# A change to a kernel

A Trainium2 kernel in raw Bass. Each change is traced through the code before it is run; then its result is given, and at the end why.

## The inputs

From the reference program:

~~~python
kernel_name = 'mk_gnn_preln_d4_gnn_r8_5c6352'
~~~

The reference program's inputs, by name, type and shape:

~~~text
x: float32 [3750, 256]
src: int32 [63750]
dst: int32 [63750]
edge_attr_64: float32 [63750, 64]
edge_type_8: int32 [63750]
L0_gnn_conv_weights: float32 [8, 4, 256, 64]
L0_gnn_attn_l: float32 [8, 4, 64]
L0_gnn_attn_r: float32 [8, 4, 64]
L0_gnn_h_bias: float32 [256]
L1_gnn_W: float32 [256, 10]
L1_gnn_bias: float32 [10]
L1_gnn_cluster_emb: float32 [10, 256]
L2_gnn_eps: float32 []
L2_gnn_ee_w1: float32 [64, 256]
L2_gnn_ee_b1: float32 [256]
L2_gnn_ee_w2: float32 [256, 256]
L2_gnn_ee_b2: float32 [256]
L2_gnn_w1: float32 [256, 1024]
L2_gnn_b1: float32 [1024]
L2_gnn_g1: float32 [1024]
L2_gnn_be1: float32 [1024]
L2_gnn_w2: float32 [1024, 1024]
L2_gnn_b2: float32 [1024]
L2_gnn_g2: float32 [1024]
L2_gnn_be2: float32 [1024]
L2_gnn_w3: float32 [1024, 256]
L2_gnn_b3: float32 [256]
L2_gnn_bn_g: float32 [256]
L2_gnn_bn_b: float32 [256]
L3_gnn_gamma: float32 [256]
L3_gnn_beta: float32 [256]
L3_gnn_W_l: float32 [256, 256]
L3_gnn_b_l: float32 [256]
L3_gnn_W_r: float32 [256, 256]
~~~

## The kernel

This version passes the check below. Parts that the changes do not touch are left out, as marked.

~~~python
from contextlib import ExitStack
import concourse.bass as bass
from concourse import mybir
P = 128
F32 = mybir.dt.float32
BF16 = mybir.dt.bfloat16
I32 = mybir.dt.int32
ALU = mybir.AluOpType
ACT = mybir.ActivationFunctionType
AX = mybir.AxisListType.X
DVE = mybir.EngineType.DVE
PE = mybir.EngineType.PE
BIG = 1e30
LN_EPS = 1e-5
class Steps:
    def __init__(self, eng, sem):
        self.eng, self.sem, self.n, self.u, self.per = eng, sem, 0, None, 0
    def __call__(self, ins):
        self.n += 1
        ins.then_inc(self.sem, 1)
        self.eng.wait_ge(self.sem, self.n if self.u is None else self.u * self.per + self.n)
    def enter(self, u, per):
        self.u, self.per, self.first = u, per, self.n
    def leave(self, trips):
        assert self.n - self.first == self.per, (self.n - self.first, self.per)
        self.n, self.u = self.first + trips * self.per, None
def gnn(nc, x, src, dst, edge_attr, edge_type, conv_w, attn_l, attn_r, h_bias, gcn_w, gcn_b, cluster,
# ... lines 28 to 42 left out
    T = LB * LT
    IT = T // 10
    IL = IT // 2
# ... lines 46 to 48 left out
    assert D == 2 * P and R * D == 2048 and NT % 2 == 0 and AW >= N + P and T * P >= E and EFULL == T - 2
    RW = D + H
    NB = 20
    NS = T // NB
    HB_ = H * NB
    assert NS * NB == T and R * RW * 2 + 4096 <= 8256
# ... lines 55 to 58 left out
    TR = T - 1
# ... lines 60 to 63 left out
    rel_d = nc.dram_tensor("rel_d", (T * P,), BF16).ap()
    key_d = nc.dram_tensor("key_d", (T * P,), F32).ap()
    xb_d = nc.dram_tensor("xb_d", (NPAD, D), F32).ap()
    with ExitStack() as ctx:
# ... lines 68 to 74 left out
        SL = sb("SL", [P, 10, D])
# ... lines 76 to 82 left out
        VAL = sb("VAL", [P, T], BF16)
        IDENT = sb("IDENT", [P, P])
        IOTA = sb("IOTA", [P, P])
        IOTP = sb("IOTP", [P, 2])
# ... lines 87 to 111 left out
        HSF = HS.rearrange("p a n -> p (a n)")
        XF = X[:, :, :].rearrange("p t n -> p (t n)")
        SLF = SL[:, :, :].rearrange("p a n -> p (a n)")
# ... lines 115 to 122 left out
        DI, SI, TI = (SLF[0:LT, 512 * i:512 * i + 512].bitcast(I32) for i in range(3))
        DF, SF = (SLF[0:LT, 1536 + 512 * i:2048 + 512 * i] for i in range(2))
        RELF = SLF[0:LT, 0:512]
        TM = HSF[:, 0:T * R].rearrange("p (t r) -> p t r", r=R)
        OHT = HSF[:, 4000:5280].bitcast(BF16).rearrange("p (h q e) -> p h q e", h=2, q=2)
        ELS = HSF[:, 6560:6560 + NT * RH].rearrange("p (t r) -> p t r", r=RH)
        CONT = SLF[0:HB_, 0:1614].bitcast(BF16)[:, 0:NS * (P + 1)].rearrange("p (b e) -> p b e", b=NS)
        HB = SLF[:, 1664:1664 + D]
        EXT = SLF[:, 1920:1920 + 2 * NB * (H + 1)].rearrange("p (i k c) -> p i k c", i=2, k=NB)
        SEL = SLF[0:HB_, 2120:2504].rearrange("p (c n) -> p c n", c=3)
        ET = XF[:, 0:HB_]
        FS, MX, GX = (XF[0:HB_, 128 + P * i:256 + P * i] for i in range(3))
        ARG, EXS = XF[0:HB_, 512:513 + P], XF[0:HB_, 704:705 + P]
        SFR, SBR, KF4, KB4 = (XF[0:1, 896 + 128 * i:896 + 128 * i + H * (NB + 1)] for i in range(4))
        CFB = XF[0:1, 1408:1408 + 2 * HB_].rearrange("o (i n) -> o i n", i=2)
        FOLLOWS, FOLLOWED, JOINS = (XF[0:1, 1600 + 264 * i:1864 + 264 * i].bitcast(BF16)[:, 0:NS * (NB + 1)]
# ... lines 139 to 147 stand in the diff
        KEY, MULT = XF[:, 2560:2560 + T], XF[:, 3060:3060 + T]
        KEYT = HSF[0:LT, 6816:7328]
        SAME = XF[:, 3560:3688].bitcast(BF16).rearrange("p (i n) -> p i n", i=2)
        BROW = OHB[0:1, 320:320 + T]
# ... lines 152 to 158 stand in the diff
        ERB = SA[:, 3200:3200 + (NT + 1) * 3 * RH // 2].bitcast(BF16)
        AW_ = SA[:, 3072:3200].rearrange("p (c n) -> p c n", c=2)
        JR, WR, KR, LR = (BG[0:1, 512 * i:512 * i + T + 1] for i in range(4))
        HTR = BG[:, 15360:15872].rearrange("p (i c n) -> p i c n", i=2, c=2)
        HT1 = BG[:, 0:NT * D].rearrange("p (i c n) -> p i c n", i=NT, c=2)
        CSR = AL[:, D:2 * D].rearrange("p (c n) -> p c n", c=2)
        OH = OHB[:, :].rearrange("p (k n) -> p k n", k=10)
        EA = [XF[:, 3688 + 256 * i:3944 + 256 * i].rearrange("p (k n) -> p k n", k=4) for i in range(3)]
        EAT = [XF[0:ED + 1, 4456 + 512 * i:4968 + 512 * i].rearrange("p (k n) -> p k n", k=4) for i in range(2)]
        HM = [XF[:, 5480 + 1024 * i:6504 + 1024 * i].rearrange("p (k n) -> p k n", k=4) for i in range(2)]
        FIRST = BG[0:LT, 3584:3584 + LB * NPAD // 2].bitcast(BF16).rearrange("p (b n) -> p b n", b=LB)
        OWN, OWNR = (BG[0:LT, 11264 + LB * K * i:11264 + LB * K * (i + 1)].rearrange("p (b k) -> p b k", b=LB)
# ... lines 171 to 181 left out
        W2S = BG[:, 4864:13056].rearrange("p (c n) -> p c n", c=KH)
        W3S = BG[:, 13056:15104].rearrange("p (c n) -> p c n", c=KH)
        STRS = [SLF[0:K, 0:20 * P], BG[0:K, 10240:10240 + 10 * P]]
        ZR = AL[:, :].rearrange("p (i n) -> p i n", i=2)
        H1T = SLF[:, 0:2048].rearrange("p (i c n) -> p i c n", i=2, c=KH)
        HIN = OHB[:, 0:512].rearrange("p (i c n) -> p i c n", i=2, c=2)
        H2R = OHB[:, 512:1024].rearrange("p (i n) -> p i n", i=2)
        WRAW = AG[:, 1, 0:1024].rearrange("p (w o n) -> p w o n", w=2, o=2)
        WLR = AG[:, 1, 1024:2048].rearrange("p (w c n) -> p w c n", w=2, c=2)
        BLR = AG[:, 1, 2048:2304]
        GMR, BTR = BG[:, 15104:15360], OHB[:, 1024:1280]
        HR = SLF[:, 2048:2560].rearrange("p (i n) -> p i n", i=2)
# ... lines 194 to 201 stand in the diff
        VBK = OHB[0:K3, 0:512]
        REST = OHB[:, :].rearrange("p (t n) -> p t n", t=5)
        SPLIT3 = BG[:, 2048:13568].bitcast(BF16).rearrange("p (t a n) -> p t a n", t=NT, a=3)
        def slots(*places):
            return [v[:, o:o + 512].bitcast(BF16) for v, o in places]
        AR = [slots(*((BG, 512 * k) for k in range(7))),
              slots(*((AL, 512 * k) for k in range(4)), *((BG, 13568 + 512 * k) for k in range(3))),
              slots(*((SUMS[:, 2, :], 2304 + 512 * k) for k in range(2)), *((AL, 512 * k) for k in range(4)),
                    (SUMS[:, 2, :], 3328))]
        NR = 7
        GROUPS = [(1024 * g, min(1024, 512 + N - 1024 * g)) for g in range(-(-AD // 1024))]
        S = {}
        def s(name):
            if name not in S:
                S[name] = sem(name)
            return S[name]
        PSF = PS[:, :, :].rearrange("p a n -> p (a n)")
        SUM_AT = [PSF[:, 1024 * i + P:1024 * i + 6 * P] for i in range(3)]
        KEY_AT = [PSF[:, 1024 * i:1024 * i + P] for i in range(3)]
# ... lines 221 to 245 left out
        def mine(eng, ins, name, value):
            ins.then_inc(s(name), 1)
            eng.wait_ge(s(name), value)
        def pairs(eng, step=None, per=0):
            assert NJ % 3 == 0
            first = step.n if step else 0
            with eng.Fori(0, NJ // 3) as w:
                for b in range(3):
                    if step:
                        step.enter(3 * w + b, per)
                    yield 3 * w + b
                    if step:
                        assert step.n - first == per
# ... lines 259 to 264 stand in the diff
            return ap.broadcast_to(shape)
        def rows(d, t):
            return d[bass.ds(t * P, P), :]
        block = ctx.enter_context(nc.Block())
        @block.sync
        def _(sp):
            def load(dst_ap, src_ap, name):
                sp.dma_start(dst_ap, src_ap).then_inc(s(name), 16)
            def row(ap, n):
                return ap.partition_broadcast(n)
            sp.wait_ge(s("edge_pads"), 4)
            for a, t in ((dst, DI), (src, SI), (edge_type, TI)):
# ... lines 277 to 289 left out
            sp.wait_ge(s("x_tail_zero"), 1)
# ... lines 291 to 296 left out
            with nc.allow_non_contiguous_dma(reason="small weight columns"):
# ... lines 298 to 302 left out
                load(GB[:, :], row(gcn_b, P), "small_in")
                load(B2C, ee_b2.rearrange("(c p) -> p c", p=P), "small_in")
                load(B1C, ee_b1.rearrange("(c p) -> p c", p=P), "small_in")
                load(SC2, eps.partition_broadcast(P), "small_in")
                for c in range(2):
                    load(ZR[:, 0, c * K:(c + 1) * K], cluster.rearrange("k (c p) -> c p k", p=P)[c], "small_in")
                for i, a in enumerate((g1, be1, g2, be2)):
                    load(COL8[:, i, :], a.rearrange("(c p) -> p c", p=P), "small_in")
            sp.wait_ge(s("dve_mark"), DVE_MARKS["relq_ready"])
            load(rel_d.rearrange("(b t e) -> t b e", b=LB, e=P), RELQ.rearrange("t (b e) -> t b e", b=LB), "rel_out")
            load(key_d.rearrange("(b t e) -> t b e", b=LB, e=P), KEYT.rearrange("t (b e) -> t b e", b=LB), "key_out")
            sp.wait_ge(s("n0_tp"), NT)
# ... lines 315 to 325 stand in the diff
                    sp.wait_ge(s("ea_used"), v - 2)
                n = min(4, EFULL - 4 * v)
                load(EA[v % 3][:, 0:n, :], edge_attr[4 * v * P:(4 * v + n) * P, :].rearrange("(k p) f -> p k f", p=P),
                     f"ea_in{v % 3}")
                if n < 4:
                    load(EA[v % 3][0:ETAIL, n, :], edge_attr[EFULL * P:E, :], f"ea_in{v % 3}")
            def x_back(t0, t1, name):
                load(X[:, t0:t1, :], xb_d[t0 * P:t1 * P, :].rearrange("(t p) d -> p t d", p=P), name)
            sp.wait_ge(s("ex_ps"), NS)
            x_back(0, SOFT_TILES, "x_back0")
            sp.wait_ge(s("dve_mark"), DVE_MARKS["loop_done"])
            x_back(SOFT_TILES, NT, "x_back1")
            def adjacency(p, g, t):
                n, (c0, w) = adj(p, g, t), GROUPS[g]
                if n >= NR:
                    sp.wait_ge(s("a_used"), n - NR + 1)
# ... lines 342 to 348 left out
            for k in range(4):
                sp.wait_ge(a_set[k], 16 * len(range(k, TR, 4)))
            sp.wait_ge(s("dve_mark"), DVE_MARKS["y_ready"])
            adjacency_from(0, 0, every)
            adjacency_from(1, 0, NR)
            sp.wait_ge(s("a_used"), every)
            load(W1S, w1.rearrange("(c p) n -> p c n", p=P), "mlp_in")
            for q in range(NT // 5):
                adjacency_from(1, max(NR, 5 * q - 5), 5 * q)
                sp.wait_ge(s("n2_hr"), 5 * q + 5)
# ... lines 359 to 372 left out
            for c, used in ((5, 24), (6, 26), (7, 29)):
                sp.wait_ge(s("a_used"), 2 * every - NT + used)
                w2_rows(c)
            sp.wait_ge(s("a_used"), 2 * every)
            sp.wait_ge(s("mlp_in"), 16)
            load(W3S, w3.rearrange("(c p) n -> p c n", p=P), "mlp_in")
            for i in range(2):
                sp.wait_ge(s(f"h2_out{i}"), 16 * 3)
            for j in pairs(sp):
                for i in range(2):
                    sp.wait_ge(s(f"h2r_free{i}"), j + 1)
                    load(H2R[:, i, :], rows(h2_d, 2 * j + i), f"h2r_in{i}")
# ... lines 385 to 387 left out
            assert {adj(2, 0, t) % NR for t in range(3)} == {0, 1, NR - 1}
            adjacency_from(2, 0, 3)
            for i in range(2):
                sp.wait_ge(s(f"m_y{i}"), NJ)
            adjacency_from(2, 3, every)
            for q in range(NT // 5):
                sp.wait_ge(s("o_ready"), 5 * q + 5)
# ... lines 395 to 397 left out
            sp.wait_ge(s("out"), 16 * (NT // 5 + 1))
            for i in range(2):
                sp.wait_ge(s(f"stage_out{i}"), 16 * NJ)
        @block.gpsimd
        def _(pool):
# ... lines 403 to 408 left out
            pool.iota(IOTP[:, :], pattern=[[P, 2]], base=0, channel_multiplier=1,
# ... lines 410 to 414 left out
            for t in range(NT):
                pool.dma_start(rows(a_d, t).rearrange("p (a n) -> p a n", a=2),
                               bc(ZRO.unsqueeze(1), [P, 2, AD // 2])).then_inc(s("a_zero"), 16)
# ... lines 418 to 426 left out
            def scatter(t):
                pool.indirect_dma_start(
                    a_d.rearrange("n (w o) -> (n w) o", o=1), bass.IndirectOffsetOnAxis(ap=IDXS[:, t:t + 1], axis=0),
                    VAL[:, t:t + 1], None,
                ).then_inc(a_set[t % 4], 16)
            def gather(t):
                if t >= 3 * NB:
                    pool.wait_ge(s("agg_ps"), t - 3 * NB + 1 + 20)
                pool.indirect_dma_start(
                    RING[:, t // NB % 3, t % NB, :], None, feat_d.rearrange("n (r d) -> (n r) d", r=R),
                    bass.IndirectOffsetOnAxis(ap=IDXST[:, t:t + 1], axis=0),
                ).then_inc(rows_in[t // NB % 3], 16)
            pool.wait_ge(s("x_biased"), 1)
# ... lines 440 to 458 stand in the diff
        def _(act):
            step = Steps(act, s("act_steps"))
            def rstd(l):
                act.wait_ge(s("norm_stats"), l + 1)
                act.activation(RS[:, :], MV[:, :, 1], ACT.Sqrt, bias=EPSC[:, 0:1]).then_inc(s("norm_sqrt"), 1)
                act.wait_ge(s("norm_scale"), l + 1)
            def norm_row(l, t):
                act.activation(ring(t), X[:, t, :], ACT.Relu, scale=RS[:, t:t + 1],
                               bias=NBI[:, t:t + 1]).then_inc(s(f"n{l}_hr"), 1)
            rstd(0)
            for t in range(NT):
                if t >= 10:
# ... lines 471 to 475 left out
            for t in range(NT):
# ... lines 477 to 487 left out
                act.dma_start(rows(feat_d, t), STAGE[:, i, :, :].rearrange("p r n -> p (r n)")).then_inc(s(f"stage_out{i}"), 16)
# ... lines 489 to 491 left out
            act.activation(SUMS[:, :, :].rearrange("p a n -> p (a n)"), bc(EPSC[:, 0:1], [P, 5 * AW]), ACT.Copy,
# ... lines 493 to 545 left out
            for g in range(NG):
                v = slice(GT * g, GT * (g + 1))
# ... lines 548 to 575 left out
            for q in range(NT // 5):
                v = slice(5 * q, 5 * q + 5)
# ... lines 578 to 608 left out
            def rows_first(p):
                act.wait_ge(s("l3_d"), 7 * p + 2)
                for i in range(2):
                    xt = X[:, bass.ds(2 * p + i, 1), :].rearrange("p a d -> p (a d)")
# ... lines 613 to 620 left out
            def rows_part(p, a):
                act.wait_ge(s("l3_d"), 7 * p + 5 + a)
                act.activation(PART[a][:, bass.ds(2 * p * D, 2 * D)], HR[:, :, :].rearrange("p i n -> p (i n)"),
# ... lines 624 to 629 left out
            def dense_pair(j, more, behind):
# ... lines 631 to 642 left out
                if more:
# ... lines 644 to 646 left out
                if more:
# ... lines 648 to 652 left out
            with act.Fori(0, NJ - 2) as w:
# ... lines 654 to 670 left out
        def _(pe):
            def turn(out_ap, in_ap, k):
                return pe.transpose(out_ap, in_ap, IDENT[0:k, 0:k])
            pe.sem_inc(s("agg_ps"), 20)
            pe.wait_ge(s("const_ready"), 3)
            pe.wait_ge(s("dve_mark"), DVE_MARKS["prep_ready"])
            for bank, a in enumerate((RELF, SF, STF, TF)):
                for b in range(LB):
                    last = turn(PS[:, bank, b * LT:(b + 1) * LT], a[:, b * P:(b + 1) * P], LT)
            for bank, q in ((4, 0), (5, 2)):
                for b in range(LB):
                    last = turn(PS[0:1, bank, b * LT:(b + 1) * LT], QC[:, q, b:b + 1], LT)
            for bank, e in ((6, 0), (7, P - 1)):
                for b in range(LB):
                    last = turn(PS[0:1, bank, b * LT:(b + 1) * LT], DF[:, b * P + e:b * P + e + 1], LT)
            last.then_inc(s("prep_t"), 1)
            pe.wait_ge(s("prep_used"), 1)
            def turn_ring(l, t):
# ... lines 689 to 692 left out
                turn(PS[:, bank, 0:P], ring(t)[:, 0:P], P)
                turn(PS[:, bank, P:D], ring(t)[:, P:D], P).then_inc(s(f"n{l}_tp"), 1)
# ... lines 695 to 702 left out
                        last = pe.matmul(PS[:, 4 + v // 8, (v % 8) * 2 * RH:(v % 8 + 1) * 2 * RH],
                                         HT[:, c, v * P:(v + 1) * P], AW_[:, c, :], start=(c == 0), stop=(c == 1))
                    if v % 8 == 7 or v == NT - 1:
                        last.then_inc(s("elr_ps"), 1)
            pe.wait_ge(s("elr_done"), 2 * 4)
            for c in range(2):
                last = pe.matmul(PS[:, 6, 0:K], CSR[:, c, :], GW[:, c, :], start=(c == 0), stop=(c == 1))
            last.then_inc(s("pe_mark"), 1)
            def table_part(t, q):
                pe.wait_ge(s("tab_free"), 4 * t + q + 1)
                for c in range(2):
                    last = pe.matmul(PS[:, 4 + q, :], HT[:, c, t * P:(t + 1) * P], WALL[:, c, q * 512:(q + 1) * 512],
# ... lines 715 to 721 stand in the diff
                    q = qs[5 * h + k]
                    pe.matmul(o, OHT[:, h, 0, k * P:(k + 1) * P], ERB[:, bass.ds(q, 3 * RH)], start=True, stop=False)
                    last = pe.matmul(o, OHT[:, h, 1, k * P:(k + 1) * P], ERB[:, bass.ds(q + 3 * RH, 3 * RH)],
                                     start=False, stop=True)
                last.then_inc(s("er_ps"), 1)
            pe.wait_ge(s("dve_mark"), DVE_MARKS["base_row"])
            pe.matmul(PS[:, 3, 0:T], ONES[0:1, :], BROW, start=True, stop=True).then_inc(s("pe_mark"), 1)
            halves = 0
            for n in range(4 * NT):
                table_part(n // 4, n % 4)
                if halves * 4 * NT <= n * 2 * IT:
                    u, h = halves // 2, halves % 2
# ... lines 734 to 739 left out
            assert halves == 2 * IT
            def soft_turn(b):
                pe.wait_ge(s("e_in"), b + 1)
                turn(PS_E, ET, P).then_inc(s("e_ps"), 1)
# ... lines 744 to 750 left out
            def soft_carry(b):
                pe.wait_ge(s("carry"), b + 1)
                for i in range(2):
                    last = turn(PS_CARRY[:, i:i + 1], CFB[:, i, :], 1)
                last.then_inc(s("carry_ps"), 1)
            def soft_back(b):
                pe.wait_ge(s("e_exp"), b + 1)
                turn(PS_EX, EXS[:, 0:P], HB_)
                pe.matmul(PS_RESC[:, 0:1], SEL[:, 0, :], EXS[:, P:P + 1], start=True, stop=False)
                pe.matmul(PS_RESC[:, 0:1], IDENT[0:1, :], ONES[0:1, 0:1], start=False, stop=True)
                for c in range(1, 3):
                    last = pe.matmul(PS_RESC[:, c:c + 1], SEL[:, c, :], EXS[:, P:P + 1], start=True, stop=True)
                last.then_inc(s("ex_ps"), 1)
# ... lines 764 to 771 stand in the diff
                pe.matmul(at[0:H + 1, 0:P], EXT[:, b % 2, k, :], OH[:, k % 10, :], start=True, stop=True)
                for c in range(2):
                    last = pe.matmul(at[:, (c + 1) * P:(c + 2) * P], RING[:, b % 3, k, c * P:(c + 1) * P],
                                     OH[:, k % 10, :], start=True, stop=True)
                last.then_inc(s("agg_ps"), 1)
            pe.wait_ge(s("sel_ready"), 1)
            def net_turn(v):
                pe.wait_ge(s(f"ea_in{v % 3}"), 16 * (v // 3 + 1) + (16 if v == NE - 1 else 0))
                if v == 1:
                    pe.wait_ge(s("ea_t"), 2)
                if v >= 2:
                    pe.wait_ge(s("hid_ready"), 2 * (v - 1) + 1)
                for k in range(2):
                    last = turn(EDGE_TURN[:, k * P:(k + 1) * P],
# ... lines 786 to 796 left out
            def hidden_sum(n):
# ... lines 798 to 802 left out
                pe.wait_ge(s("added"), n + 8)
# ... lines 804 to 838 left out
            def weight_sums():
                pe.wait_ge(s("added"), T + 10)
                for t in range(NT):
                    last = turn(PS_DEN[:, (H + 1) * t:(H + 1) * (t + 1)], SUMS[0:H + 1, 0, t * P:(t + 1) * P], H + 1)
                last.then_inc(s("pe_mark"), 1)
            def sums_turn(t):
                if t >= 2:
                    pe.wait_ge(s("f0_done"), t - 1)
                for c in range(2):
                    last = turn(PS_SUMS1[t % 2][:, c * P:(c + 1) * P], SUMS[:, c + 1, t * P:(t + 1) * P], P)
                last.then_inc(s("f0_tp"), 1)
            def row_turn(t):
# ... lines 851 to 853 left out
                for c in range(2):
                    last = turn(PS_ROW1[t % 2][:, c * P:(c + 1) * P], ring(t)[:, c * P:(c + 1) * P], P)
# ... lines 856 to 882 left out
            def cluster_turn(t):
                return turn(PS[:, 4 + t // 15, t % 15 * K3:(t % 15 + 1) * K3], ACC[0:K3, 1, t * P:(t + 1) * P], K3)
            pe.wait_ge(s("ys_ready"), 1)
            turned = 0
            for g, (c0, w) in enumerate(GROUPS):
                if g >= 2:
                    pe.wait_ge(s("d_free"), g - 1)
                if g == 2:
                    pe.wait_ge(s("deg_sb"), 8)
                    for b in range(LB):
                        last = turn(PS[0:LT, 7, b * K3:(b + 1) * K3], VBK[:, b * LT:(b + 1) * LT], K3)
# ... lines 894 to 909 left out
                while g >= 2 and (turned + 1) * P <= GROUPS[g - 1][0] - 512:
# ... lines 911 to 918 left out
            for q in range(NQ + 1):
                if q < NQ:
                    if q >= 4:
                        pe.wait_ge(s("g1_st"), q - 3)
                    for t in range(4 * q, min(4 * q + 4, NT)):
                        last = turn(PS[0:K, q % 4, (t % 4) * P:(t % 4 + 1) * P], Z[:, t, :], P)
# ... lines 925 to 947 left out
            def edge_part(i, j):
                for f in range(2):
                    for c in range(2):
                        last = pe.matmul(PS[:, 2 * i, f * P:(f + 1) * P], EW2[:, c, f * P:(f + 1) * P],
                                         HS[:, c, bass.ds((2 * j + i) * P, P)], start=(c == 0), stop=(c == 1))
# ... lines 953 to 972 left out
            def turn_hidden(i, j, l):
# ... lines 974 to 976 left out
                for c in range(KH):
                    last = turn(PS[:, 4 + 2 * i + c // 4, (c % 4) * P:(c % 4 + 1) * P], ZR[:, i, c * P:(c + 1) * P], P)
                last.then_inc(s(f"m_t{i}"), 1)
            def dense_pair(j, more):
# ... lines 981 to 986 left out
                if more:
# ... lines 988 to 990 left out
                if more:
# ... lines 992 to 994 left out
                if more:
# ... lines 996 to 1003 left out
            with pe.Fori(0, NJ - 1) as j:
# ... lines 1005 to 1007 left out
            for w in range(2):
                pe.wait_ge(s("m_out1"), NJ + 1)
                for c in range(2):
                    for o in range(2):
                        last = turn(PS[:, 6 + w, (2 * c + o) * P:(2 * c + o + 1) * P], WRAW[:, w, o, c * P:(c + 1) * P], P)
# ... lines 1013 to 1061 left out
        def _(dve):
            step = Steps(dve, s("dve_steps"))
            tt, ts, stt, cp = dve.tensor_tensor, dve.tensor_scalar, dve.scalar_tensor_tensor, dve.tensor_copy
# ... lines 1065 to 1072 left out
            step(cp(DF, DI))
            step(cp(SF, SI))
            step(cp(TF, TI))
            step(stt(out=STF, in0=SF, scalar=float(R), in1=TF, op0=ALU.mult, op1=ALU.add))
            step(ts(QC[:, 0, :], v3(DF)[:, :, 0], float(N), None, ALU.min))
            step(cp(QI[:, 0, :], QC[:, 0, :]))
            step(ts(QI[:, 1, :], QI[:, 0, :], 7, 7, ALU.logical_shift_right, ALU.logical_shift_left))
            step(cp(QC[:, 1, :], QI[:, 1, :]))
            step(ts(QC[:, 2, :], QC[:, 1, :], 3.0 * RH / P, None, ALU.mult))
            step(tt(v3(RELF), v3(DF), bc(QC[:, 0, :].unsqueeze(2), [LT, LB, P]), ALU.subtract))
            step(stt(out=KEYT, in0=SF, scalar=4096.0, in1=RELF, op0=ALU.mult, op1=ALU.add))
            tt(v3(RELQ), v3(DF), bc(QC[:, 1, :].unsqueeze(2), [LT, LB, P]), ALU.subtract).then_inc(s("dve_mark"), 1)
# ... lines 1085 to 1087 left out
            cp(IDXST[:, :], PS[:, 2, 0:T]).then_inc(s("idx_ready"), 1)
            cp(IDXS[:, :], PS[:, 1, 0:T]).then_inc(s("idx_ready"), 1)
            step(cp(DREL[:, 0:T], PS[:, 0, 0:T]))
            step(cp(DREL[:, T:T + 5], PS[:, 0, 0:5]))
            step(cp(BASE[:, :], PS[0:1, 4, 0:T]))
            step(cp(QR, PS[0:1, 5, 0:T]))
            mine(dve, tt(TM, bc(PS[:, 3, 0:T].unsqueeze(2), [P, T, R]), bc(IOTA[:, 0:R].unsqueeze(1), [P, T, R]),
                         ALU.is_equal), "prep_used", 1)
            b20 = lambda a: a.rearrange("o (b k) -> o b k", k=NB)
            step(cp(LR[:, 0:T], PS[0:1, 7, 0:T]))
            step(dve.memset(JR, 0.0))
            step(tt(JR[:, 1:T], PS[0:1, 6, 1:T], LR[:, 0:T - 1], ALU.is_equal))
            step(tt(WR[:, 0:T], PS[0:1, 6, 0:T], LR[:, 0:T], ALU.is_equal))
            for row, first, to in ((KFR, 0, 1), (KBR, 1, 0)):
                step(tt(KR[:, 0:T], WR[:, 0:T], JR[:, first:first + T], ALU.mult))
                step(dve.memset(row, -BIG))
                step(ts(row[:, :, to:to + NB], b20(KR[:, 0:T]), BIG, -BIG, ALU.mult, ALU.add))
            step(ts(JNR[:, :, 0:NB], b20(JR[:, 0:T]), BIG, -BIG, ALU.mult, ALU.add))
            step(ts(JNR[:, :, NB], b20(JR[:, 1:T + 1])[:, :, NB - 1], BIG, -BIG, ALU.mult, ALU.add))
# ... lines 1107 to 1137 left out
            cp(CSR, bc(CSUM.unsqueeze(2), [P, 2, P])).then_inc(s("dve_mark"), 1)
            def take_turned(l, t):
                dve.wait_ge(s(f"n{l}_tp"), t + 1)
                cp(HT[:, :, t * P:(t + 1) * P], PS[:, t % 4, 0:D].rearrange("p (c n) -> p c n", c=2))\
# ... lines 1142 to 1146 left out
            for q in range(4):
# ... lines 1148 to 1150 left out
                cp(ELS[:, 8 * q:8 * q + n, :], v[:, :, 0, :]).then_inc(s("elr_done"), 1)
                cp(ER.rearrange("p (t r) -> p t r", r=RH)[:, 8 * q:8 * q + n, :], v[:, :, 1, :])\
# ... lines 1153 to 1155 left out
            cp(CW[:, :], PS[:, 6, 0:K]).then_inc(s("tab_free"), 4)
            er3 = ERB.rearrange("p (t a r) -> p t a r", a=3, r=RH)
            er1 = ER.rearrange("p (t r) -> p t r", r=RH)
            step(dve.memset(er3[:, NT:NT + 1, :, :], 0.0))
            for a in range(3):
                step(cp(er3[:, 0:NT, a, :], er1))
                if a < 2:
                    step(tt(er1, er1, er3[:, 0:NT, a, :], ALU.subtract))
            dve.engine_nop().then_inc(s("dve_mark"), 1)
            cp(BROW, BASE[:, :]).then_inc(s("dve_mark"), 1)
            step(stt(out=KEY0, in0=IDXS[:, :], scalar=4096.0, in1=DREL[:, 0:T], op0=ALU.mult, op1=ALU.add))
            dve.wait_ge(s("zero_ready"), 1)
            dve.wait_ge(s("pe_mark"), PE_MARKS["base_ps"])
            step(tt(MULT0, PS[:, 3, 0:T], DREL[:, 0:T], ALU.add))
            step(ts(MULT0, MULT0, float(N), 512.0, ALU.min, ALU.add))
            step(tt(TCOL, TCOL, MULT0, ALU.subtract))
# ... lines 1172 to 1216 stand in the diff
                step(cp(to, row))
            for i in range(2):
                step(dve.memset(EAT[i][ED:ED + 1, :, :], 1.0))
            dve.wait_ge(s("dst_in"), 16 * 3 * H)
            step(dve.memset(CONT, 0.0))
            step(tt(CONT[:, :, 1:P], D80[:, :, 1:P], D80[:, :, 0:P - 1], ALU.is_equal))
            ts(CONT, CONT, BIG, -BIG, ALU.mult, ALU.add).then_inc(s("cont_ready"), 1)
            dve.wait_ge(s("cont_ready"), 1)
            dve.wait_ge(s("tab_free"), 4 * NT + 4)
            for i in range(3):
                step(dve.memset(SUM_AT[i][:, 0:P], 0.0))
            step(dve.memset(PS[0:1, 7, 256:256 + 2 * H * (NB + 1)], -BIG))
            dve.sem_inc(s("dve_mark"), 2)
            h3 = lambda a: a.rearrange("o (h k) -> o h k", h=H)
            def soft_in(b):
# ... lines 1232 to 1235 left out
                step(cp(h3(KF4), bc(FOLLOWS[:, b:b + 1, :], [1, H, NB + 1])))
                step(cp(h3(KB4), bc(FOLLOWED[:, b:b + 1, :], [1, H, NB + 1])))
# ... lines 1238 to 1245 left out
            def soft_rows(b):
                dve.wait_ge(s("ends_ps"), b + 1)
                if b > 0:
                    step(cp(h3(PS_LAST)[:, :, 0:1], h3(SFR)[:, :, NB:NB + 1]))
                step(dve.tensor_tensor_scan(SFR, KF4, PS_LAST, -BIG, ALU.add, ALU.max))
                step(dve.tensor_tensor_scan(SBR[:, ::-1], KB4[:, ::-1], PS_FIRST[:, ::-1], -BIG, ALU.add, ALU.max))
                step(tt(h3(CFB[:, 0, :]), h3(SFR)[:, :, 0:NB], bc(JOINS[:, b:b + 1, 0:NB], [1, H, NB]), ALU.add))
                tt(h3(CFB[:, 1, :]), h3(SBR)[:, :, 1:NB + 1], bc(JOINS[:, b:b + 1, 1:NB + 1], [1, H, NB]),
# ... lines 1254 to 1262 left out
            def gat_one_hot(n):
                k = slice(5 * (n % 2), 5 * (n % 2) + 5)
                mine(dve, tt(OH[:, k, :], bc(IOTA[:, :].unsqueeze(1), [P, 5, P]),
                             bc(DREL[:, 5 * n:5 * n + 5].unsqueeze(2), [P, 5, P]), ALU.is_equal), "oh_ready", n + 1)
# ... lines 1267 to 1270 left out
            dve.sem_inc(s("added"), 10)
            SOFT_DVE = {3: soft_in, 5: soft_local, 8: soft_rows, 11: soft_shift}
            for b in range(NS):
                _, base = nc.values_load_multi_w_load_instructions(
                    BASE[:, NB * b:NB * (b + 1)], engines=[DVE], min_val=0, max_val=N,
                    skip_runtime_bounds_check_because="clamped to N when it was computed")
                for k in range(NB):
                    n = NB * b + k
                    if k % 10 == 0:
                        gat_one_hot(n // 5 + 1)
                    if b > 0 and k == 0:
                        dve.wait_ge(s("ex_ps"), b + 1)
# ... lines 1283 to 1306 stand in the diff
                    BASE[:, first:first + n], engines=[DVE], min_val=0, max_val=N,
                    skip_runtime_bounds_check_because="clamped to N when it was computed")
                return base
            def first_one_hot(b, q):
                return stt(out=FIRST[:, b, 5 * q * P:5 * (q + 1) * P].rearrange("p (t n) -> p t n", t=5),
                    in0=bc(IOTA[0:LT, :].unsqueeze(1), [LT, 5, P]), scalar=QC[:, 0, b:b + 1],
                    in1=bc(TILE0[:, 5 * q:5 * q + 5].unsqueeze(2), [LT, 5, P]), op0=ALU.subtract, op1=ALU.is_equal)
            def attention_weights():
                dve.wait_ge(s("pe_mark"), PE_MARKS["f0_den"])
                den = PS_DEN.rearrange("p (t c) -> p t c", t=NT)
                step(ts(RDN, den[:, :, 1:H + 1], 1e-30, None, ALU.max))
                cp(DG[:, :], den[:, :, 0]).then_inc(s("dve_mark"), 1)
                step(dve.reciprocal(RDN, RDN))
            def attention_out(t):
                dve.wait_ge(s("f0_tp"), t + 1)
                for h in range(H):
                    o = slice(h * DH, (h + 1) * DH)
# ... lines 1324 to 1332 left out
            def group_scale(g):
                v = slice(GT * g, GT * (g + 1))
# ... lines 1335 to 1341 left out
            def home():
                step(ts(TILE0, IOTA[0:LT, 0:NT], -float(P), None, ALU.mult))
# ... lines 1344 to 1364 left out
            def logits_out():
                dve.wait_ge(s("pe_mark"), PE_MARKS["n1_ps"])
                step(tt(Y, PS_LOGIT.rearrange("p (t k) -> p t k", k=K), bc(CW[:, :].unsqueeze(1), [P, NT, K]), ALU.add))
                tt(Y, Y, bc(DG[:, :].unsqueeze(2), [P, NT, K]), ALU.mult).then_inc(s("dve_mark"), 1)
                dve.wait_ge(s("dve_mark"), DVE_MARKS["y_ready"])
                step(tt(CB2, PS_CB2, B2C, ALU.add))
                step(ts(SC2, SC2, 2.0, None, ALU.add))
            def cluster_sums():
                for g, (c0, w) in enumerate(GROUPS):
                    dve.wait_ge(s("a_used"), adj(0, g, NT - 1) + 1)
                    v = PS[0:K3, 2 * (g % 2):2 * (g % 2) + 2, :].rearrange("p a n -> p (a n)")
                    if g == 0:
                        step(cp(VBK, v[:, 0:512]))
                    o = 512 if g == 0 else 0
                    cp(ACC[0:K3, 1, c0 + o - 512:c0 + w - 512], v[:, o:w]).then_inc(s("d_free"), 1)
                    if g == 1:
# ... lines 1381 to 1383 left out
                        for a in range(3):
                            step(cp(OWN3[:, :, a, :], OWNR if a else OWN))
# ... lines 1386 to 1388 left out
            def neighbours(p, into, held, banks, ahead=None, beside=None):
                for g, (c0, w) in enumerate(GROUPS):
# ... lines 1391 to 1394 left out
                    if g == 0:
                        step(cp(held, v[:, :, 0:512]))
# ... lines 1397 to 1400 left out
                    for n in range(GR * g, min(GR * (g + 1), TR)):
# ... lines 1402 to 1405 left out
                        a = into[:, :, bass.ds(base[n % 10], 1)]
# ... lines 1407 to 1410 left out
            for a in range(3):
                step(cp(YS[:, :, a, :], Y if a == 0 else Z))
# ... lines 1413 to 1427 left out
            step(tt(Z, Z, bc(DG[:, :].unsqueeze(2), [P, NT, K]), ALU.mult))
            step(tt(Z, Z, bc(GB[:, :].unsqueeze(1), [P, NT, K]), ALU.add))
            step(dve.tensor_reduce(ZM, Z, AX, ALU.max))
            tt(Z, Z, bc(ZM.unsqueeze(2), [P, NT, K]), ALU.subtract).then_inc(s("dve_mark"), 1)
# ... lines 1432 to 1434 left out
            tt(Z, Z, bc(ZM.unsqueeze(2), [P, NT, K]), ALU.mult).then_inc(s("dve_mark"), 1)
# ... lines 1436 to 1445 left out
            def split_rest(k, part, rows_in, high):
                dve.wait_ge(s("split"), 3 * k + part)
                mine(dve, tt(REST, rows_in if part == 1 else REST, high, ALU.subtract), "rest", 2 * k + part)
            for q in range(NT // 5):
                k = 5 * q % 10
                split_rest(q, 1, SL[:, k:k + 5, :], SPLIT3[:, 5 * q:5 * q + 5, 0, :])
                for t in range(5 * q, 5 * q + 5):
# ... lines 1453 to 1455 left out
                    for c in range(2):
                        last = ts(AG[:, c, t * P:(t + 1) * P], PS[:, 4 + t % 4, c * P:(c + 1) * P], SC2, CB2[:, c:c + 1],
# ... lines 1458 to 1466 left out
            cp(IDENTB, IDENT[:, :])
            dve.wait_ge(s("mlp_bias"), 16 * 7)
            for i in range(2):
                dve.sem_inc(s(f"m_out{i}"), 1)
                dve.sem_inc(s(f"h2r_free{i}"), 1)
# ... lines 1472 to 1476 left out
            def dense_in(i, j):
                dve.wait_ge(s(f"m_ee{i}"), j + 1)
                mine(dve, tt(HIN[:, i, :, :], AG[:, :, bass.ds((2 * j + i) * P, P)],
                             PS[:, 2 * i, 0:D].rearrange("p (c n) -> p c n", c=2), ALU.add), f"m_hin{i}", j + 1)
            def hidden_stats(i, j, l):
# ... lines 1482 to 1488 left out
                mine(dve, dve.bn_aggr(SM[:, i, 0:2], STAT[:, i, 0:12]), f"m_var{i}", n)
                mine(dve, scalars(SM, i, f"m_sqrt{i}", n), f"m_scale{i}", n)
            def dense_out(i, j):
# ... lines 1492 to 1494 left out
                mine(dve, tt(yr, PS[:, 4 + 2 * i, 0:D], B3R, ALU.add), f"m_out{i}", j + 2)
                mine(dve, tt(yr, yr, H2R[:, i, :], ALU.add), f"h2r_free{i}", j + 2)
# ... lines 1497 to 1499 left out
                mine(dve, dve.bn_aggr(YM[:, i, 0:2], STAT[:, i, 0:6]), f"y_var{i}", j + 1)
                step(scalars(YM, i, f"y_sqrt{i}", j + 1))
                step(ts(yr, yr, YM[:, i, 3:4], YM[:, i, 4:5], ALU.mult, ALU.add))
                step(tt(yr, yr, GNR, ALU.mult))
                step(tt(yr, yr, BNR, ALU.add))
                xt = X[:, bass.ds(2 * j + i, 1), :].rearrange("p a d -> p (a d)")
                step(stt(out=xt, in0=yr, scalar=0.0, in1=xt, op0=ALU.max, op1=ALU.add))
            def mean_factor(j):
                a = SUMS[:, 0:1, bass.ds(2 * j * P, 2 * P)]
                step(ts(a, a, 1.0, None, ALU.max))
                dve.nop(nofuse=True)
                step(dve.reciprocal(a, a))
            def rows_stats(p, l):
                if l:
                    dve.wait_ge(s("l3_a"), 7 * p + 2)
                for i in range(2):
                    of = HR[:, i, :] if l else X[:, bass.ds(2 * p + i, 1), :].rearrange("p a d -> p (a d)")
# ... lines 1517 to 1523 left out
            def rows_scale(p, l):
                v = slice(2 * l, 2 * l + 2)
# ... lines 1526 to 1530 left out
            def rows_affine(p):
                dve.wait_ge(s("l3_a"), 7 * p + 4)
                step(tt(HR, HR, bc(GMR.unsqueeze(1), [P, 2, D]), ALU.mult))
                step(tt(HR, HR, bc(BTR.unsqueeze(1), [P, 2, D]), ALU.add))
                ts(HR, HR, 0.0, None, ALU.max).then_inc(s("l3_d"), 1)
            def rows_rest(p, a):
                dve.wait_ge(s("l3_a"), 7 * p + 5 + a)
                h = HR[:, :, :].rearrange("p i n -> p (i n)")
                tt(h, h, PART[a][:, bass.ds(2 * p * D, 2 * D)], ALU.subtract).then_inc(s("l3_d"), 1)
# ... lines 1540 to 1544 left out
            def dense_pair(j, more, behind):
# ... lines 1546 to 1553 left out
                if more:
# ... lines 1555 to 1558 left out
                if more:
# ... lines 1560 to 1567 left out
            with dve.Fori(0, NJ - 2) as w:
                step.enter(w, 4 * 3 + 2 * 7 + 2 + 6)
                dense_pair(w + 1, True, True)
                step.leave(NJ - 2)
# ... lines 1572 to 1577 left out
            step(tt(X[:, :, :], X[:, :, :], bc(BLR.unsqueeze(1), [P, NT, D]), ALU.add))
# ... lines 1579 to 1582 left out
            def mean_of(q):
                v = slice(5 * q * P, 5 * (q + 1) * P)
                tt(SG[:, :, v], SG[:, :, v], bc(SUMS[:, 0:1, v], [P, 2, 5 * P]), ALU.mult).then_inc(s("o_mean"), 1)
# ... lines 1586 to 1588 left out
            assert GROUPS[-1][0] - 512 >= (NT // 5 - 1) * 5 * P and 3 * GR >= TR
# ... lines 1590 to 1618 left out
~~~

## The check

Each version is built for the chip and then run in the instruction-level simulator with its race detector on. The run must end, and the outputs must be finite and agree with the reference within bounds. A version can fail by a data race, a semaphore race, a deadlock, NaN or inf, wrong values, a read of memory that it has not written, or a refusal by the build. The simulator fills memory that was never written with NaN and refuses most reads of bytes that still belong to an earlier tile.

## Change 1, to the kernel above

~~~diff
--- before.py
+++ after.py
@@ -139,9 +139,10 @@
                                     .rearrange("o (b k) -> o b k", b=NS) for i in range(3))
         SOFT_TILES = 10
         RDN = OHB[:, 1024:1024 + NT * H].rearrange("p (t h) -> p t h", h=H)
-        SOON = 2 * IT
+        CT = 5
+        SOON = CT * IT
+        CB = 13
         LEAD = 85
-        LAST = T - NB
         NG = 3
         GT = NT // NG
         HOME_LAG = GT + 3
@@ -152,7 +153,7 @@
         RING = BG[:, 0:3 * NB * RW].rearrange("p (i k n) -> p i k n", i=3, k=NB)
         HT = BG[:, 0:2 * NPAD].rearrange("p (c n) -> p c n", c=2)
         SA = BG[:, 2 * NPAD:15872]
-        RB = SA[:, 6144:6784].bitcast(BF16).rearrange("p (h e) -> p h e", h=2)
+        RB = [v.bitcast(BF16).rearrange("p (h e) -> p h e", h=2) for v in (SA[:, 6144:6784], SA[:, 7296:7936])]
         QR = SA[0:1, 6784:6784 + T].bitcast(I32)
         TMP = OHB[:, 0:10 * RH].rearrange("p (h n) -> p h n", h=2)
         ER = SA[:, 2048:2048 + NT * RH]
@@ -194,8 +195,8 @@
         PART = [HS[:, 0, 0:NPAD].bitcast(BF16), HS[:, 1, 0:NPAD].bitcast(BF16), AG[:, 0, 0:NPAD].bitcast(BF16)]
         ZRO = SA[:, 0:AD // 4].bitcast(BF16)
         KEY0, TCOL, MULT0 = SA[:, 1088:1088 + T], SA[:, 4688:4688 + T], SA[:, 5188:5188 + T]
-        KEYR = SLF[:, 0:2 * P].rearrange("p (i n) -> p i n", i=2)
-        SAME0 = SLF[:, 2 * P:3 * P].bitcast(BF16).rearrange("p (i n) -> p i n", i=2)
+        KEYR = SLF[:, 0:2 * CT * P].rearrange("p (i k n) -> p i k n", i=2, k=CT)
+        SAME0 = SLF[:, 2 * CT * P:5 * CT * P // 2].bitcast(BF16).rearrange("p (k n) -> p k n", k=CT)
         IDENTB = IOTA[:, 0:P // 2].bitcast(BF16)
         SG = BG[:, 0:2 * NPAD].rearrange("p (c n) -> p c n", c=2)
         VB = OHB[:, 0:1024].rearrange("p (c n) -> p c n", c=2)
@@ -259,6 +260,11 @@
                         step.n = first
             if step:
                 step.n, step.u = first + NJ * per, None
+        def counted_at(n):
+            b, k = n // NB, n % NB
+            c = SOON + CB * b + k * CB // NB
+            new = (k + 1) * CB // NB > k * CB // NB
+            return c if new and c < T else None
         def ring(t):
             return SL[:, t % 10, :]
         def bc(ap, shape):
@@ -315,11 +321,16 @@
             load(HB, row(h_bias, P), "hb_in")
             sp.wait_ge(s("rel_out"), 16)
             sp.wait_ge(s("key_out"), 16)
-            with sp.Fori(0, IT) as u:
-                for h in range(2):
-                    sp.wait_ge(s("oht_ready"), 2 * u + h + 1)
-                    load(RB[:, h, :], rel_d[bass.ds((10 * u + 5 * h) * P, 5 * P)].partition_broadcast(P), f"rb_in{h}")
-                    load(KEYR[:, h, :], key_d[bass.ds((2 * u + h) * P, P)].partition_broadcast(P), f"key_in{h}")
+            with sp.Fori(0, IT // 2) as w:
+                for b in range(2):
+                    u = 2 * w + b
+                    for h in range(2):
+                        sp.wait_ge(s("oht_ready"), 2 * u + h + 1)
+                        load(RB[b][:, h, :], rel_d[bass.ds((10 * u + 5 * h) * P, 5 * P)].partition_broadcast(P),
+                             f"rows{b}_in{h}")
+                    sp.wait_ge(s("val_ready"), u + 1)
+                    load(KEYR[:, b, :, :].rearrange("p k n -> p (k n)"),
+                         key_d[bass.ds(CT * u * P, CT * P)].partition_broadcast(P), f"rows{b}_in1")
             sp.wait_ge(s("x_out"), 16)
             for v in range(NE):
                 if v >= 3:
@@ -440,19 +451,22 @@
             pool.dma_start(xb_d.rearrange("(t p) d -> p t d", p=P), X[:, :, :]).then_inc(s("x_out"), 16)
             pool.wait_ge(s("a_zero"), 16 * NT)
             for t in range(SOON):
-                if t % 2 == 0:
-                    pool.wait_ge(s("val_ready"), t // 2 + 1)
+                if t % CT == 0:
+                    pool.wait_ge(s("val_ready"), t // CT + 3)
                 scatter(t)
             pool.wait_ge(s("dve_mark"), DVE_MARKS["er_all"])
             pool.wait_ge(s("idx_ready"), 2)
             for i in range(2):
                 pool.wait_ge(s(f"stage_out{i}"), 16 * NJ)
-            for t in range(T + LEAD):
-                if t < T:
-                    gather(t)
-                if SOON <= t - LEAD < TR:
-                    pool.wait_ge(s("val_batch"), (t - LEAD) // NB - SOON // NB + 1)
-                    scatter(t - LEAD)
+            counted = SOON
+            for t in range(T):
+                gather(t)
+                while counted < TR and counted - SOON < (t - LEAD) * CB // NB:
+                    if (counted - SOON) % CB == 0:
+                        pool.wait_ge(s("val_batch"), (counted - SOON) // CB + 1)
+                    scatter(counted)
+                    counted += 1
+            assert counted == TR
             pool.wait_ge(s("l3_d"), 7 * (NJ - 1) + 1)
             pool.memset(SG, 0.0).then_inc(s("acc_zero"), 1)
         @block.scalar
@@ -715,7 +729,7 @@
                                      start=(c == 0), stop=(c == 1))
                 last.then_inc(s("tab_ps"), 1)
             def er_half(u, h, qs):
-                pe.wait_ge(s("oht_ready"), 2 * u + h + 3)
+                pe.wait_ge(s("oht_ready"), 2 * u + h + 5)
                 pe.wait_ge(s("er_done"), 2 * u + h + 1)
                 for k in range(5):
                     o = PS[:, h, k * 3 * RH:(k + 1) * 3 * RH]
@@ -764,8 +778,9 @@
             def gat_sum(b, k):
                 n = NB * b + k
                 at = SUM_AT[n % 3]
-                if n >= SOON:
-                    turn(KEY_AT[n % 3], bc(KEY[:, n:n + 1], [P, P]), P)
+                c = counted_at(n)
+                if c is not None:
+                    turn(KEY_AT[n % 3], bc(KEY[:, c:c + 1], [P, P]), P)
                 if k == 0:
                     pe.wait_ge(s("ex_sb"), b + 1)
                 pe.wait_ge(s("msg_ready"), n + 1)
@@ -1172,45 +1187,54 @@
             step(stt(out=TCOL, in0=DREL[:, 0:T], scalar=0.0, in1=TCOL, op0=ALU.is_equal, op1=ALU.mult))
             step(tt(MULT0, MULT0, TCOL, ALU.add))
             step(stt(out=IDXS[:, :], in0=IDXS[:, :], scalar=float(AD), in1=MULT0, op0=ALU.mult, op1=ALU.add))
-            dve.sem_inc(s("oht_ready"), 2)
+            dve.sem_inc(s("oht_ready"), 4)
             dve.sem_inc(s("er_done"), 2)
-            def dst_one_hot(u, h):
-                dve.wait_ge(s(f"key_in{h}"), 16 * (u + 1))
-                n = bass.ds(2 * u + h, 1)
-                ts(SAME0[:, h, :], KEYR[:, h, :], KEY0[:, n], 0.0, ALU.is_equal, ALU.add, accum_out=MULT0[:, n])
-                dve.wait_ge(s(f"rb_in{h}"), 16 * (u + 1))
-                ts(OHT[:, h, 0, :], RB[:, h, :], IOTP[:, 0:1], None, ALU.is_equal)
-                mine(dve, ts(OHT[:, h, 1, :], RB[:, h, :], IOTP[:, 1:2], None, ALU.is_equal), "oht_ready", 2 * u + h + 3)
-            def er_step(u, more):
+            dve.sem_inc(s("val_ready"), 2)
+            def dst_one_hot(u, h, b, v):
+                dve.wait_ge(s(f"rows{b}_in{h}"), 16 * (1 + h) * (v + 1))
+                ts(OHT[:, h, 0, :], RB[b][:, h, :], IOTP[:, 0:1], None, ALU.is_equal)
+                mine(dve, ts(OHT[:, h, 1, :], RB[b][:, h, :], IOTP[:, 1:2], None, ALU.is_equal), "oht_ready", 2 * u + h + 5)
+            def counts(u, b):
+                for k in range(CT):
+                    n = bass.ds(CT * u + k, 1)
+                    last = ts(SAME0[:, k, :], KEYR[:, b, k, :], KEY0[:, n], 0.0, ALU.is_equal, ALU.add,
+                              accum_out=MULT0[:, n])
+                step(last)
+            def values(u):
+                v = bass.ds(CT * u, CT)
+                cp(VAL[:, v], MULT0[:, v]).then_inc(s("val_ready"), 1)
+            def er_step(u, following=None):
                 for h in range(2):
                     dve.wait_ge(s("er_ps"), 2 * u + h + 1)
                     mine(dve, dve.tensor_reduce(
                         TMP[:, h, :].rearrange("p (k c) -> p k c", k=5),
                         PS[:, h, 0:15 * RH].rearrange("p (k a c) -> p k c a", k=5, a=3), AX, ALU.add),
                         "er_done", 2 * u + h + 3)
-                    if more:
-                        dst_one_hot(u + 1, h)
+                    if following:
+                        dst_one_hot(u + 1, h, *following)
                 tm = TMP.rearrange("p h (k c) -> p (h k c)", c=RH)
                 step(tt(tm.rearrange("p (k h) -> p k h", h=H), tm.rearrange("p (k h) -> p k h", h=H),
                         bc(TM[:, bass.ds(10 * u, 10), :].rearrange("p k r -> p (k r)").unsqueeze(2), [P, 10 * R, H]),
                         ALU.mult))
                 step(dve.tensor_reduce(AL[:, bass.ds(10 * u * H, 10 * H)].rearrange("p (k h) -> p k h", h=H),
                                        tm.rearrange("p (k r h) -> p k h r", k=10, h=H), AX, ALU.add))
-                if more:
+                if following:
+                    counts(u + 1, following[0])
                     values(u + 1)
-            def values(u):
-                cp(VAL[:, bass.ds(2 * u, 2)], MULT0[:, bass.ds(2 * u, 2)]).then_inc(s("val_ready"), 1)
             dve.wait_ge(s("n0_tp"), NT)
             dve.wait_ge(s("hb_in"), 16)
             tt(X[:, :, :], X[:, :, :], bc(HB.unsqueeze(1), [P, NT, D]), ALU.add).then_inc(s("x_biased"), 1)
             for h in range(2):
-                dst_one_hot(0, h)
+                dst_one_hot(0, h, 0, 0)
+            counts(0, 0)
             values(0)
-            with dve.Fori(0, IT - 1) as u:
-                step.enter(u, 2)
-                er_step(u, True)
-                step.leave(IT - 1)
-            er_step(IT - 1, False)
+            with dve.Fori(0, IT // 2 - 1) as w:
+                step.enter(w, 2 * 3)
+                er_step(2 * w, (1, w))
+                er_step(2 * w + 1, (0, w + 1))
+                step.leave(IT // 2 - 1)
+            er_step(IT - 2, (1, IT // 2 - 1))
+            er_step(IT - 1)
             dve.wait_ge(s("x_out"), 16)
             cp(KEY, KEY0).then_inc(s("dve_mark"), 1)
             for to, row in ((FOLLOWS, KFR), (FOLLOWED, KBR), (JOINS, JNR)):
@@ -1283,24 +1307,25 @@
                         dve.wait_ge(s("added"), n + 10)
                         c = SUMS[:, 0:3, bass.ds(base[0], 1)]
                         step(tt(c, c, PS_RESC.unsqueeze(2), ALU.mult))
-                        if n > SOON:
-                            cp(VAL[:, n - NB:n], MULT[:, n - NB:n]).then_inc(s("val_batch"), 1)
+                        if SOON + CB * (b - 1) < TR:
+                            v = slice(SOON + CB * (b - 1), min(SOON + CB * b, T))
+                            cp(VAL[:, v], MULT[:, v]).then_inc(s("val_batch"), 1)
                     if b + 1 < NS and k in SOFT_DVE:
                         SOFT_DVE[k](b + 1)
                     dve.wait_ge(s("agg_ps"), n + 21)
                     a = SUMS[:, :, bass.ds(base[k], P)]
                     add = tt(a, a, SUM_AT[n % 3].rearrange("p (a n) -> p a n", a=5), ALU.add)
                     add._wait_ge(s("added"), n + 10)
-                    if n < SOON:
+                    c = counted_at(n)
+                    if c is None:
                         add.then_inc(s("added"), 1)
                     else:
-                        ts(SAME[:, n % 2, :], KEY_AT[n % 3], KEY[:, n:n + 1], 0.0, ALU.is_equal, ALU.add,
-                           accum_out=MULT[:, n:n + 1]).then_inc(s("added"), 1)
+                        ts(SAME[:, n % 2, :], KEY_AT[n % 3], KEY[:, c:c + 1], 0.0, ALU.is_equal, ALU.add,
+                           accum_out=MULT[:, c:c + 1]).then_inc(s("added"), 1)
                     if k % 10 == 6 and n // 5 + 1 < T // 5:
                         gat_one_hot(n // 5 + 1)
             dve.wait_ge(s("added"), T + 10)
-            cp(VAL[:, T - NB:T], MULT[:, T - NB:T]).then_inc(s("val_batch"), 1)
-            dve.wait_ge(s("val_batch"), (T - SOON) // NB)
+            dve.wait_ge(s("val_batch"), -(-(TR - SOON) // CB))
             dve.sem_inc(s("dve_mark"), 1)
             def bases(first, n):
                 _, base = nc.values_load_multi_w_load_instructions(
~~~

### Trace

1. Hunks in order.
 - Constants: CT=5, SOON=CT*IT, CB=13; LAST removed.
 - RB becomes two buffers, the second at SA[:, 7296:7936].
 - KEYR becomes [P,2,5,128] at SLF 0:1280; SAME0 becomes [P,5,128] bf16 after it.
 - `counted_at(n)` is new.
 - The sync loop runs IT//2 trips of two, with semaphores `rows{b}_in{h}` and a `val_ready` wait.
 - Pool: early scatters in fives; late scatters follow a 13-per-20 schedule.
 - `er_half` threshold goes +3 to +5; `gat_sum` turns KEY column c.
 - DVE: initial increments, `dst_one_hot`, `counts`, `values`, `er_step`, the loop, the VAL batches and the count in the main loop change.

2. Sizes. KEY is XF 2560:2560+T, MULT starts at 3060 and SAME at 3560, so T is at most 500. KEYT has 512 columns, so LB=4. The numbers fit T=500, IT=50, NS=25, SOON=250, TR=499. R=8, H=4, RH=32, NT=30, NPAD=3840. IT is even, so `IT // 2` drops no trip.

3. Does the second RB overlap something live? SA is BG 7680:15872, 8192 wide. ERB ends at 3200+1488=4688, TCOL at 5188, MULT0 at 5688, the old RB at 6784, QR at 7284. The new one spans 7296:7936, 640 fp32 = 1280 bf16 = 2x640. HTR (SA 7680:8192) and RING (BG 0:15600) share bytes with it. RING is filled only after the pool waits for `DVE_MARKS["er_all"]`, behind the last RB read. HTR's uses are left out; its 2x2x128 shape suggests a per-tile staging buffer, while the first layer uses HT at this time. No printed view conflicts.

4. SLF: KEYR ends at 1280, SAME0 at 1600, HB begins at 1664, EXT at 1920. Old contents are `ring` rows; sync waited `n0_tp` NT before loading HB, so PE has read them. CONT (0:1614) is memset on DVE after the loop, when every KEYR load has been waited for. The widened views are free in time.

5. Sync loop by hand, with `oht_ready` starting at 4 and `val_ready` at 2. u=0 needs 1, 2 and `val_ready` 1. u=1 needs 3, 4 and 2. Both pass at once. u=2 needs `oht_ready` 5, meaning OHT(0,0) is done, which read RB[0] h=0; then 6, OHT(0,1); then `val_ready` 3, values(0). u=49 needs 99 and 100 (OHT(47,0) and OHT(47,1)) and 50 (values(47)). Each reload therefore follows the reader of its own slot.

6. Two DMAs share `rows{b}_in1`. Can a later load fill the count? The reader waits 16*2*(v+1), the full total of both, and the next increments of that semaphore come from u+2, issued only after OHT(u,1), which already passed this wait. The Trainium skill's DMA page warns that in-flight DMAs sharing a semaphore make partial counts meaningless; here only the full total is used. `rows{b}_in0` has one DMA per trip and waits 16*(v+1). `counts` reads KEYR after the h=1 wait, so it is covered.

7. DVE loop. `er_step(2 * w, (1, w))` prepares u=2w+1 with b=1 on its (w+1)th load. `er_step(2 * w + 1, (0, w + 1))` prepares 2w+2 on load w+2 of b=0. w=0..23 covers steps 0 to 47; `er_step(48, (1, 24))` prepares 49 on load 25; `er_step(49)` ends. Each step with a follower calls `step` three times, twice in its own body and once in `counts`, so `2 * 3` satisfies the assertion in `leave`. The tuples are non-empty, so `if following` tests no register.

8. Counts: `last` alone is stepped. VectorE's queue is strict FIFO by the Trainium skill's TensorE page, and its increment fires at completion, so the four earlier accumulator writes are behind it before `values` copies MULT0. MULT0 was last read by the stepped IDXS `stt`. OHT(u+1,h) is written after `er_ps` 2u+h+1, so PE is finished with OHT(u,h). PE waits 2u+h+5 = 4 + (2u+h+1), the right item.

9. Pool early part: t=0 waits 3 = values(0), t=245 waits 52 = 2+50. Each five columns are in place. No DVE, PE or sync wait in the printed loop needs pool work at this point beyond the `x_out` copy, issued earlier.

10. Late schedule, producer. In block b, k=0 gives 13//20=0, so None; k=1 gives offset 0; k=3 gives 1; k=4 gives 2; k=19 gives 12. There are 13 distinct columns from 250+13b. In block 19, 497, 498 and 499 come at k=1, 3, 4; later ones have c>=500 and return None. All 250 columns are written once.

11. Batches: at block b, k=0, after `added` n+10, the slice from 250+13(b-1) is copied, b=1..20 (13*19=247<249). b=20 copies 497:500, all written in block 19. There are twenty increments; the DVE's last wait is ceil(249/13)=20, and the pool's largest is 247//13+1=20.

12. Late schedule, consumer. The first scatter is at t=87 ((2*13)//20=1), waiting for batch 1 at n=20. Batch j+1 is wanted at t=20j+87. That gather already waited for sum 20j+27, while the batch is copied at n=20j+20. Does PE reach sum 20j+27 without the pool? Its rows were gathered by then; the soft work for the next block looks at most to row about 20j+59. No cycle. `counted` hits 499 at (t-85)*13//20>=249, so t=469, and the assertion holds. Each tile 0..498 goes out once, on `a_set[t % 4]`, matching sync's `len(range(k,TR,4))`.

13. Main loop: where c is None, `add` increments `added`; otherwise the `ts` behind it does. One per n either way. `c` as an AP is finished before it becomes an integer.

14. KEY turn starts at n=1 now, not n=100. Is KEY written? `cp(KEY, KEY0)` precedes all soft work on DVE, and PE reached n=1 only after `ex_sb` 1 and `msg_ready` 1, whose soft chain starts behind it. PSUM: KEY_AT is columns 0:128 of banks 0, 2, 4, next to SUM_AT. Slot reuse rests on `pe.wait_ge(s("added"), n + 8)` in `hidden_sum`, which means sum n-3 has been added, its count included. The caller's order is left out; the same position served n>=100. DVE reads after `agg_ps` n+21, which follows the turn.

15. MULT and SAME at XF 3060:3688 are now written early. EA starts at 3688, FOLLOWS and its kin end at 2392, and x_back0 fills only 0:2560; x_back1 waits for `loop_done`. X itself was saved under `x_out`, waited for before `cp(KEY, KEY0)`. VAL batches and scatters in flight touch different columns.

16. Weighing: no fault was found in thresholds, schedules or lifetimes. The riskiest access is the second RB buffer at SA 7296:7936, since several views are not printed; the `er_all` wait closes its late side and `n0_tp` its early one. The next is the early KEY_AT turn, closed by `added` n+8. The forecast is a pass.

Verdict before the run: it passes the check (chance of passing: 85 in 100).

### Result

The version passed the check. It also gave the right result on a Trainium2 chip.

## Why change 1 passed

A near version failed with a data race:

~~~text
RaceCondition: Single-core race (core 0)
WRITE(SL) without proper synchronization with prior op WRITE(SL) which is DVE instruction #172, but this WRITE is only synchronized with DVE instructions through #171.
Prior Instruction I-29822 : DVE TensorScalarPtr wait:S[oht_ready]>=6 out=[dt.bfloat16@SL_set+2560:[[5120, 128], [1, 128]], dt.float32@BG_set+12868:[[15872, 128], [1, 1]]] in=[dt.float32@SL_set:[[2560, 128], [1, 128]], dt.float32@BG_set+8768:[[15872, 128], [1, 1]], 0] op0=AluOpType.is_equal reverse0=False op1=AluOpType.add reverse1=False apply_transpose=False is_tensor_scalar_addr=False is_scalar_tensor_tensor=False is_tensor_tensor_scan=False negate_second_output=False 
[cut]
~~~

From that version to this one:

~~~diff
--- before.py
+++ after.py
@@ -197,5 +197,5 @@
         KEY0, TCOL, MULT0 = SA[:, 1088:1088 + T], SA[:, 4688:4688 + T], SA[:, 5188:5188 + T]
         KEYR = SLF[:, 0:2 * CT * P].rearrange("p (i k n) -> p i k n", i=2, k=CT)
-        SAME0 = SLF[:, 2 * CT * P:2 * CT * P + P].bitcast(BF16).rearrange("p (i n) -> p i n", i=2)
+        SAME0 = SLF[:, 2 * CT * P:5 * CT * P // 2].bitcast(BF16).rearrange("p (k n) -> p k n", k=CT)
         IDENTB = IOTA[:, 0:P // 2].bitcast(BF16)
         SG = BG[:, 0:2 * NPAD].rearrange("p (c n) -> p c n", c=2)
@@ -1198,5 +1198,5 @@
                 for k in range(CT):
                     n = bass.ds(CT * u + k, 1)
-                    last = ts(SAME0[:, k % 2, :], KEYR[:, b, k, :], KEY0[:, n], 0.0, ALU.is_equal, ALU.add,
+                    last = ts(SAME0[:, k, :], KEYR[:, b, k, :], KEY0[:, n], 0.0, ALU.is_equal, ALU.add,
                               accum_out=MULT0[:, n])
                 step(last)
~~~

The easiest place to break is the scratch output of `counts`. Five `ts` instructions are issued with no wait between them; only the fifth is passed to `step(last)`. Each must write a mask besides its `accum_out`, so the masks must not share bytes within one call.

This version uses `SAME0[:, k, :]`, with SAME0 shaped `k=CT`: five disjoint slots at SLF 1280:1600, below HB at 1664. The next call reuses them only after `step(last)` has waited.

The near version had two slots and wrote `SAME0[:, k % 2, :]`, so k=2 rewrote k=0's bytes. Its message names a DVE `TensorScalarPtr` writing `SL_set+2560` (bf16 elements, fp32 column 1280), accumulating into `BG_set+12868` (7680+5188, the start of MULT0) and carrying `oht_ready]>=6`. That is k=0 of `counts(0, 0)`, instruction #172. The later write is synchronized only through #171; it is likely k=2.

The rule comes from the message: two DVE writes to the same bytes need a wait or an explicit drain between them, even on one engine. In the passing kernel before the change, `SAME0[:, h, :]` was protected by the `mine` wait on `oht_ready`. No printed line reads the mask values, so harm on a chip from the near version is not shown; not run.

The trace in hindsight. The pass was forecast, but the place where the near version broke was never closed. Step 8 came closest: it saw that only `last` is stepped and followed the accumulator writes, not the mask outputs. Step 4 placed SAME0 at 1280 to 1600 and checked only its lifetime. The missing reason is five slots for five unwaited writes.

Step 16 says `n0_tp` closes the "early one" for the second RB. That wait shows PE has finished with the `ring` rows in SL; no printed line ties it to users of SA 7296:7936. Step 3 rested on unseen uses of HTR, step 14 on the unseen caller order.

The recounted schedule numbers hold: thresholds 3 and 52, twenty batches, t=87 and t=469. The run supports the buffer placement and the early KEY turns in the simulator and in one chip result.

To carry over. When a change batches several VectorE instructions under one final wait, check that every output, including a mask written only to obtain `accum_out`, has its own bytes within the batch.
